# A change to a kernel

A Trainium2 kernel in raw Bass. Each change is traced through the code before it is run; then its result is given, and at the end why.

## The inputs

From the reference program:

~~~python
kernel_name = 'mk_gnn_preln_d2_gnn_r16_b816f7'
~~~

The reference program's inputs, by name, type and shape:

~~~text
x: float32 [6250, 128]
src: int32 [206250]
dst: int32 [206250]
L0_gnn_W_enc: float32 [128, 128]
L0_gnn_b_enc: float32 [128]
L0_gnn_msg_W1: float32 [2, 128, 256]
L0_gnn_msg_b1: float32 [2, 128]
L0_gnn_msg_W2: float32 [2, 128, 128]
L0_gnn_msg_b2: float32 [2, 128]
L0_gnn_upd_W: float32 [2, 128, 256]
L0_gnn_upd_b: float32 [2, 128]
L0_gnn_ln_g: float32 [2, 128]
L0_gnn_ln_b: float32 [2, 128]
L0_gnn_W_out: float32 [128, 128]
L0_gnn_b_out: float32 [128]
L1_gnn_Wl: float32 [3, 128, 128]
L1_gnn_bl: float32 [3, 128]
L1_gnn_Wr: float32 [3, 128, 128]
~~~

## The kernel

This version passes the check below. Parts that the changes do not touch are left out, as marked.

~~~python
from contextlib import ExitStack
import concourse.bass as bass
from concourse import mybir
F32 = mybir.dt.float32
BF16 = mybir.dt.bfloat16
I32 = mybir.dt.int32
ALU = mybir.AluOpType
ACT = mybir.ActivationFunctionType
AX = mybir.AxisListType.X
N = 6250
E = 206250
D = 128
P = 125
NT = N // P
ET = E // P
PAIRS = ET // 2
L0 = 2
L1 = 3
EPS = 1e-5
PARTS = 3
ROW = PARTS * D
W = D + 1
CELL = 128
GROUP = 4
PAIRED = NT // 2
BODY = 2 * NT // GROUP
FIRST = [0, NT // GROUP]
LAST = [(NT - 1) // GROUP, BODY - 1]
RING = 5
CHUNKS = [(0, 3)] + [(g, 2) for g in range(3, BODY, 2)]
OWN = [0, 5]
PAY = 2 * NT + 2
SAMPLE = 33
COLS = 36
WIN = 128 * COLS
RG = 4
RK = COLS // RG
FOLD = NT // 4 * 2
MAGIC = 1.5 * 2.0 ** 23
assert RG * RK == COLS and ET % SAMPLE == 0 and sum(n for _, n in CHUNKS) == BODY and len(CHUNKS) % 2 == 0 and BODY % RING == 0
assert NT * P == N and ET * P == E and NT % 2 == 0 and ET % 2 == 0
ENC, MSG, UPD_H, UPD_M, OUT, LIN_L, LIN_R = 0, 1, 5, 7, 9, 10, 13
NW = 16
B_ENC, B_1, B_UPD, LN_G, LN_B, B_OUT, B_LIN = 0, 1, 3, 5, 7, 9, 10
NB = 13
LOADS = NW + 2 * L0 + NB
STAGES = ["enc", "ab0", "upd0", "ab1", "upd1", "out", "lin0", "lin1", "lin2"]
PB = 5
STAGE0 = {name: PB + NT * k for k, name in enumerate(STAGES)}
SPLITS = ["ab0", "ab1"]
EDGE = ["ab0", "ab1", "lin0", "lin1", "lin2"]
AGG_STAGES = ["upd0", "upd1", "lin0", "lin1", "lin2"]
TB = 10
NB_LOOPS = NT // TB
assert NB_LOOPS * TB == NT and TB % 2 == 0 and TB % PB == 0
class Steps:
    def __init__(self, eng, sem):
        self.eng, self.sem, self.base, self.k, self.i, self.per = eng, sem, 0, 0, None, 0
    def now(self):
        return self.base + self.k if self.i is None else self.i * self.per + (self.base + self.k)
    def did(self, ins):
        ins.then_inc(self.sem, 1)
        self.k += 1
        return self.now()
    def after(self, value):
        self.eng.wait_ge(self.sem, value)
    def last(self):
        self.after(self.now())
    def enter(self, i, per):
        self.base, self.k, self.i, self.per = self.base + self.k, 0, i, per
    def leave(self, times):
        assert self.k == self.per, (self.k, self.per)
        self.base, self.k, self.i = self.base + times * self.per, 0, None
def build(nc, x, src, dst, W_enc, b_enc, msg_W1, msg_b1, msg_W2, msg_b2, upd_W, upd_b, ln_g, ln_b,
          W_out, b_out, Wl, bl, Wr, out):
    with ExitStack() as ctx:
        def sb(name, shape, dt=F32):
            return ctx.enter_context(nc.sbuf_tensor(name, shape, dt))
        def sem(name):
            return ctx.enter_context(nc.semaphore(name))
        table_dram = [nc.dram_tensor(f"table_{n}", [N, ROW], BF16, kind="Internal").ap() for n in "ab"]
        sums_dram = [nc.dram_tensor(f"sums_{u}", [N + P, W], F32, kind="Internal").ap() for u in range(2)]
        slots_dram = nc.dram_tensor("slots_turned", [PAIRED, 2, 2 * NT, CELL], BF16, kind="Internal").ap()
        Hf = sb("Hf", [128, (NT + 1) * D])
        Hs = Hf[0:P, :].rearrange("p (t d) -> p t d", d=D)
        H = Hs[:, 1:NT + 1, :]
        AGGf = sb("AGGf", [128, (NT + 1) * W])
        AGGs = AGGf[0:P, :].rearrange("p (t d) -> p t d", d=W)
        AGG = AGGs[:, 1:NT + 1, :]
        selfs = sb("selfs", [128, NT + 1])
        half = NT * ROW // 2
        tabf = sb("tabf", [128, 2 * half])
        TAB = tabf[0:P, :].bitcast(BF16).rearrange("p (n t c d) -> p n t c d", n=2, t=NT, c=PARTS)
        wnat = tabf[:, 0:(NW + L0) * D].rearrange("p (w d) -> p w d", d=D)
        AGG1 = tabf[0:P, 0:NT * W].rearrange("p (t d) -> p t d", d=W)
        X = tabf[0:P, half:half + NT * D].rearrange("p (t d) -> p t d", d=D)
        wT = sb("wT", [D, NW, D])
        wM = sb("wM", [D, L0, D])
        bias = sb("bias", [P, NB, D])
        b2col = sb("b2col", [D, L0])
        b2upd = sb("b2upd", [P, L0, D])
        abias = sb("abias", [P, L0, 2, D])
        ident = sb("ident", [128, 128])
        before = sb("before", [P, P])
# ... lines 105 to 111 left out
        sq = sb("sq", [P, NT])
        degc = sb("degc", [P, NT])
        invdeg = sb("invdeg", [P, NT])
        ones_bf = sb("ones_bf", [128, 128], BF16)
        ident_bf = sb("ident_bf", [128, 128], BF16)
        below_bf = sb("below_bf", [128, 128], BF16)
        col1 = sb("col1", [128, 128], BF16)
        row1 = sb("row1", [128, 1])
        tilec = sb("tilec", [128, 2, NT + 2])
        junk = sb("junk", [P, 1])
        zrow = sb("zrow", [P, W])
        slots = sb("slots", [128, 2, NT + 1, NT], BF16)
        lo = sb("lo", [1, NT + 2])
        loi = sb("loi", [1, NT + 2], I32)
        placed = sb("placed", [128, 2])
        missing = sb("missing", [1, 2])
        missingi = sb("missingi", [1, 1], I32)
        arena_words = 11790
        arena = sb("arena", [128, arena_words])
        def carver(memory, words):
            at = [0]
            def carve(shape, dt=F32):
                n = 1
                for k in shape[1:]:
                    n *= k
                size = (n + 1) // 2 if dt == BF16 else n
                a = memory[0:shape[0], at[0]:at[0] + size]
                at[0] += size
                assert at[0] <= words, (at[0], words)
                if dt != F32:
                    a = a.bitcast(dt)[:, 0:n]
                dims = " ".join(f"d{k}" for k in range(1, len(shape)))
                return a.rearrange(f"p ({dims}) -> p {dims}", **{f"d{k}": shape[k] for k in range(1, len(shape))})
            return carve
        carve = carver(arena, arena_words)
        tile_in = carve([P, PB, 2, D])
        hT = carve([128, 2, 2, 128])
        raw = carve([P, PB, 2, D])
        rest = carve([P, PB, 2, D])
        tmp = carve([P, PB, 2, D])
        carve = carver(arena, arena_words)
        srci = carve([P, ET], I32)
        dsti = carve([P, ET], I32)
# ... lines 155 to 159 left out
        same = carve([P, 2, P])
        earlier = carve([P, 2, P])
        nearl = carve([P, 2])
        wsel = carve([P, 2, 2])
        rows = carve([P, 2, 2, PARTS, D], BF16)
        part = carve([P, 2, 2, D])
        msum = carve([P, 2, W])
        msg = carve([P, 2, W])
        carve = carver(arena, arena_words)
        slist = [carve([P, 2, n * GROUP * CELL], BF16) for _, n in (CHUNKS[0], CHUNKS[1])]
        toN = carve([P, RING, 2, GROUP * CELL], BF16)
        toE = carve([128, RING, GROUP, 126], BF16)
        mparts = carve([128, RING, GROUP, ROW + 2], BF16)
        mrest = carve([128, 2, GROUP, D])
        cur = carve([P, 2, ROW], BF16)
        curS = carve([128, 2 * NT, 2], BF16)
        carve = carver(arena, arena_words)
        oneE = carve([128, RING, GROUP, 2, 126], BF16)
        cells = carve([P, RING, GROUP, 126], BF16)
        curS2 = carve([128, 2 * NT, 2, 2], BF16)
        carve = carver(Hf, NT * D)
        one_cell = carve([128, 2, COLS, NT], BF16)
        payload = carve([128, 2, COLS, PAY], BF16)
        carve = carver(AGGf, NT * W)
        one_slot = carve([128, COLS, CELL], BF16)
        ranks_bf = carve([128, 2, RG, RK * NT], BF16)
        prod = carve([128, COLS, NT], BF16)
        carve = carver(Hf, NT * D)
        dstl = carve([P, ET], I32)
        samp = carve([P, NT])
        less = carve([P, NT + 1, NT])
        nless = carve([P, NT + 1])
        carve = carver(arena, arena_words)
        win = carve([128, 2, 2, COLS], I32)
        node = carve([128, 2, 2, COLS])
        off1 = carve([128, 2, 2, COLS])
        srct = carve([128, 2, 3, COLS])
        inside = carve([128, 2, 2, COLS])
        q1 = carve([128, 2, COLS, 2], BF16)
# ... lines 199 to 217 left out
        psum = ctx.enter_context(nc.psum_tensor("psum", [128, 8, 512], F32))
        bank = [psum[:, k, :] for k in range(8)]
        psRank = psum[:, 0:RG, 0:RK * NT]
        psTot, psSlot, psTurn, psCount = bank[4], bank[5], bank[6], bank[7]
        psMsg, psA = [bank[1]] + bank[4:8], bank[2:4]
        psT = [bank[0], bank[1]]
        psO = bank[2:2 + PB]
# ... lines 225 to 245 left out
        s_dve = sem("vector_step")
# ... lines 247 to 250 left out
        s_tab = sem("linear_table_ready")
# ... lines 252 to 291 left out
        o_dve = sem("sort_vector_step")
        o_fill = sem("sort_fill_counted")
        o_sum = sem("sort_fill_summed")
        o_flag = sem("sort_flag_ready")
        f_list = [sem(f"cells_slot_list_loaded{b}") for b in range(2)]
        f_cur = [sem(f"cells_tile_rows_copied{u}") for u in range(2)]
        f_own = sem("cells_tile_slots_copied")
        f_one = sem("cells_count_column_set")
        f_toN = sem("cells_node_onehots_ready")
        f_toE = sem("cells_slot_onehots_ready")
        f_gat = sem("cells_rows_gathered")
        f_hi = sem("cells_high_part_ready")
        f_rest = sem("cells_rest_ready")
        f_mid = sem("cells_middle_part_ready")
        f_lo = sem("cells_low_part_ready")
        f_sca = sem("cells_messages_summed")
        f_add = sem("cells_part_added")
        f_agg = sem("cells_aggregate_copied")
        l_own = sem("linear_tile_slots_copied")
        l_from = sem("linear_onehots_ready")
        l_C = sem("linear_counts_ready")
        l_Cc = sem("linear_counts_copied")
        l_sum = sem("linear_rows_summed")
        l_add = sem("linear_part_added")
        l_agg = sem("linear_aggregate_copied")
        def hold(eng, name, s, value):
            eng.wait_ge(s, value)
            eng.sem_inc(gate[name], 1)
        def load_flag(eng):
            eng.wait_ge(o_flag, 1)
            return eng.value_load(missingi[0:1, 0:1], min_val=0, max_val=1)
        def edge_sp(sp, k, miss):
            with sp.If(miss < 1):
                if k < L0:
                    cells_sp(sp, k)
            with sp.If(miss > 0):
                general_sp(sp, k)
        def edge_pool(pool, k, miss):
            with pool.If(miss < 1):
                cells_pool(pool, k) if k < L0 else linear_pool(pool, k - L0)
            with pool.If(miss > 0):
                general_pool(pool, k)
        def edge_pe(pe, k, miss):
            with pe.If(miss < 1):
                cells_pe(pe, k) if k < L0 else linear_pe(pe, k - L0)
            with pe.If(miss > 0):
                general_pe(pe, k)
        def edge_act(act, k, miss):
            with act.If(miss < 1):
                cells_act(act, k) if k < L0 else linear_act(act, k - L0)
            with act.If(miss > 0):
                general_act(act, k)
        def edge_dve(dve, step, k, miss):
            with dve.If(miss < 1):
                cells_dve(dve, k) if k < L0 else counts_dve(dve, k - L0)
            with dve.If(miss > 0):
                general_dve(dve, step, k)
        def pairs(a):
            return a.rearrange("p c (n e) -> p c n e", e=2)
        def columns(numbers, width, count):
            a = numbers[:, 0:width].rearrange("p (o n e) -> p o n e", o=1, e=2)
            return a.to_broadcast([128, count, width // 2, 2])
        def along(values, width):
            c = values.shape[1]
            return values.rearrange("p c (o e) -> p c o e", o=1).to_broadcast([128, c, width // 2, 2])
        def twice(a):
            return a.rearrange("p (t o) -> p t o", o=1).to_broadcast([128, COLS, 2])
        def sort_sp(sp):
            sp.dma_start(dstl, dst.rearrange("(p t) -> p t", p=P)).then_inc(o_dst, 16)
            sp.wait_ge(o_lo, 1)
            def window(t, u):
                start = sp.value_load(loi[0:1, t], min_val=0, max_val=E - WIN)
                for n, ends in enumerate((src, dst)):
                    sp.dma_start(win[:, u, n, :], ends[bass.ds(start, WIN)].rearrange("(p t) -> p t", p=128)
                                 ).then_inc(o_win[u], 16)
            window(slice(0, 1), 0)
            with sp.Fori(0, NT // 2) as i:
                for u in range(2):
                    sp.wait_ge(o_read, i * 2 + (u + 2))
                    window(bass.ds(i * 2 + (u + 1), 1), 1 - u)
        def sort_pool(pool):
            with pool.Fori(0, NT // 2) as i:
                for u in range(2):
                    hold(pool, "pool", o_pay, i * 2 + (u + 3))
                    hold(pool, "pool", o_perm, i * 2 + (u + 1))
                    pool.tensor_tensor(payload[:, u, :, NT:2 * NT], one_cell[:, u],
                                       pay[:, u, :].rearrange("p (t o) -> p t o", o=1).to_broadcast([128, COLS, NT]),
                                       ALU.mult).then_inc(o_mul, 1)
# ... lines 380 to 402 left out
            def fill(n, u):
                pe.wait_ge(o_slot, n + 3)
                pe.wait_ge(o_mul, n + 3)
                pe.wait_ge(o_mulv, n + 3)
                pe.wait_ge(o_S, n + 2)
                for t in range(COLS):
                    m = pe.matmul(psSlot[:, 0:PAY], one_slot[:, t, :], payload[:, u, t, :], start=t == 0, stop=t == COLS - 1)
                m.then_inc(o_perm, 1)
                pe.wait_ge(o_ST, n + 2)
                pe.wait_ge(o_S, n + 3)
                pe.transpose(psTurn[0:2 * NT, 0:CELL // 2].bitcast(BF16), Sb[:, u, :], ident_bf[:]).then_inc(o_turn, 1)
# ... lines 414 to 422 left out
        def sort_act(act):
            def totals(n, u):
                act.wait_ge(o_tot, n + 3)
                act.wait_ge(o_rank, n + 2)
                act.copy(rtot[:, u], psTot[:, 0:RG * NT].rearrange("p (g c) -> p g c", g=RG)).then_inc(o_totc, 1)
            def copy_ranks(n, u):
                act.wait_ge(o_rank, n + 3)
                act.wait_ge(o_prod, n + 1)
                act.copy(ranks_bf[:, u], psRank).then_inc(o_rkc, 1)
            totals(0, 0)
            copy_ranks(0, 0)
            with act.Fori(0, NT // 2) as i:
                for u in range(2):
# ... lines 436 to 440 left out
                    act.copy(selfs[:, bass.ds(i * 2 + (u + 1), 1)], psSlot[:, 2 * NT:2 * NT + 1])
                    act.copy(Sb[:, u, :], psSlot[:, 0:2 * NT]).then_inc(o_S, 1)
                    act.wait_ge(o_turn, i * 2 + (u + 3))
                    act.wait_ge(o_store[u], i * 32 + 32)
                    act.copy(STb[:, u, :], psTurn[0:2 * NT, 0:CELL // 2].bitcast(BF16)).then_inc(o_ST, 1)
                    act.wait_ge(o_ST, i * 2 + (u + 3))
                    for n in range(2):
# ... lines 448 to 451 left out
        def sort_dve(dve):
# ... lines 453 to 540 left out
            dve.tensor_scalar(missingi[:], missing[:, 0:1], 0.0, None, ALU.is_gt).then_inc(o_flag, 1)
        def group_done(i, k, pos, extra=0):
            return i * BODY + (BODY + k * (PAIRED * BODY + extra) + pos + 1)
        def before_it(i, k, pos, buffers, extra=0):
            at = pos % BODY
            last = at - buffers if at >= buffers else max(q for q in range(BODY) if q % buffers == at) - BODY
            return group_done(i, k, pos - at + last, extra)
        def cell(pos, c):
            return divmod(pos % BODY * GROUP + c, NT)
        def add_parts(i, k, u):
            return i * 4 + (k * (4 * PAIRED + 2) + (2 if u == 0 else 0) + 1)
        def part_sums(u, p, width):
            return psA[u][0:P, p * D:p * D + width].rearrange("p (o d) -> p o d", o=1)
        def cells_sp(sp, k):
            sp.wait_ge(s_tE, STAGE0[EDGE[k]] + NT)
            for u in range(2):
                sp.wait_ge(o_store[u], 32 + 32 * PAIRED)
            def load(i, pair, tile, c):
                g0, n = CHUNKS[c]
                g1, n1 = CHUNKS[c - 2]
                sp.wait_ge(f_toN, group_done(i, k, g1 + n1 - 1 - (BODY if c < 2 else 0), 3))
                for a in range(2):
                    sp.dma_start(slist[c % 2][:, a, 0:n * GROUP * CELL],
                                 slots_dram[pair, a, g0 * GROUP:(g0 + n) * GROUP, :]
                                 .rearrange("o c e -> o (c e)").to_broadcast([P, n * GROUP * CELL])).then_inc(f_list[c % 2], 16)
                if c in OWN:
                    u = OWN.index(c)
                    sp.wait_ge(f_gat, group_done(i, k, LAST[u] - BODY, 2))
                    sp.dma_start(cur[:, u], TAB[:, 1, tile(u)].rearrange("p o c d -> p (o c d)")).then_inc(f_cur[u], 16)
            with sp.Fori(0, PAIRED) as i:
                for c in range(len(CHUNKS)):
                    load(i, bass.ds(i, 1), lambda u: bass.ds(i * 2 + u, 1), c)
            load(PAIRED, slice(0, 1), lambda u: slice(u, u + 1), 0)
        def cells_pool(pool, k):
            hold(pool, "pool", s_tE, STAGE0[EDGE[k]] + NT)
            pool.memset(mparts[:, :, :, ROW:ROW + 1], 1.0).then_inc(f_one, 1)
            hold(pool, "pool", f_one, k + 1)
            def own_slots(tile, u):
                pool.tensor_copy(curS[:, u * NT:(u + 1) * NT], slots[:, 1, tile, :].rearrange("p o c -> p c o").to_broadcast([128, NT, 2])
                                 ).then_inc(f_own, 1)
# ... lines 581 to 591 left out
        def cells_pe(pe, k):
            def gather(i, pos):
                for u in range(2):
                    if pos % BODY == FIRST[u]:
                        pe.wait_ge(f_cur[u], i * 16 + (k * (PAIRED + 1 - u) + pos // BODY + 1) * 16)
                pe.wait_ge(f_toN, group_done(i, k, pos, 3))
                pe.wait_ge(f_rest, before_it(i, k, pos, RING))
                b = pos % BODY % RING
                for c in range(GROUP):
# ... lines 601 to 608 left out
            def scatter(i, pos):
                pe.wait_ge(f_toE, group_done(i, k, pos, 1))
                pe.wait_ge(f_lo, group_done(i, k, pos))
                for u in range(2):
                    if pos == FIRST[u]:
                        pe.wait_ge(f_agg, i * 2 + (k * (NT + 1) + u + 2))
                for c in range(GROUP):
                    u, t = cell(pos, c)
                    m = pe.matmul(psA[u][0:P, 0:ROW + 1], toE[:, pos % RING, c, 0:P], mparts[:, pos % RING, c, 0:ROW + 1],
                                  start=t == 0, stop=t == NT - 1, skip_group_check=True)
                m.then_inc(f_sca, 1)
# ... lines 620 to 625 left out
        def cells_act(act, k):
            with act.Fori(0, PAIRED) as i:
                def high(pos):
                    act.wait_ge(f_gat, group_done(i, k, pos, 2))
                    act.wait_ge(f_sca, before_it(i, k, pos, RING))
                    act.activation(mparts[:, pos % RING, :, 0:D], psMsg[pos % RING].rearrange("p (c d) -> p c d", d=D), ACT.Relu
                                   ).then_inc(f_hi, 1)
                def middle(pos):
                    act.wait_ge(f_rest, group_done(i, k, pos))
                    act.copy(mparts[:, pos % RING, :, D:2 * D], mrest[:, pos % 2]).then_inc(f_mid, 1)
                for pos in range(BODY):
                    if pos:
                        middle(pos - 1)
                    high(pos)
                middle(BODY - 1)
        def cells_dve(dve, k):
            def by_node(i, pos):
                g = pos % BODY
                c = max(n for n, (g0, _) in enumerate(CHUNKS) if g0 <= g)
                at = (g - CHUNKS[c][0]) * GROUP * CELL
                per = len(CHUNKS) // 2
                n = pos // BODY * per + c // 2
                dve.wait_ge(f_list[c % 2], i * (per * 32) + (k * (PAIRED * per + 1 - c % 2) * 32 + 32 * (n + 1)))
                dve.wait_ge(f_gat, before_it(i, k, pos, RING, 2))
                dve.tensor_scalar(toN[:, g % RING], slist[c % 2][:, :, at:at + GROUP * CELL], row1[0:P, :], None, ALU.is_equal
                                  ).then_inc(f_toN, 1)
            def by_slot(i, pos):
                g = pos % BODY
                for u in range(2):
                    if g == FIRST[u]:
                        dve.wait_ge(f_own, i * 2 + (k * (NT + 1) + pos // BODY * 2 + u + 1))
                dve.wait_ge(f_sca, before_it(i, k, pos, RING))
                dve.tensor_tensor(pairs(toE[:, g % RING]), columns(col1, 126, GROUP),
                                  along(curS[:, g * GROUP:(g + 1) * GROUP], 126), ALU.is_equal).then_inc(f_toE, 1)
            def rest_of(i, pos):
                dve.wait_ge(f_hi, group_done(i, k, pos))
                dve.wait_ge(f_lo, before_it(i, k, pos, 2))
                dve.scalar_tensor_tensor(out=mrest[:, pos % 2], in0=psMsg[pos % RING].rearrange("p (c d) -> p c d", d=D), scalar=0.0,
                                         in1=mparts[:, pos % RING, :, 0:D], op0=ALU.max, op1=ALU.subtract).then_inc(f_rest, 1)
            def sums(i, at, u, pos):
                hold(dve, "dve", f_sca, group_done(i, k, pos))
                add = add_parts(i, k, u)
                dve.tensor_tensor(AGGs[:, at, :], AGGs[:, at, :], part_sums(u, 2, W), ALU.add).then_inc(f_add, 1)
                hold(dve, "dve", f_add, add)
                dve.tensor_tensor(AGGs[:, at, 0:D], AGGs[:, at, 0:D], part_sums(u, 1, D), ALU.add).then_inc(f_add, 1)
                hold(dve, "dve", f_add, add + 1)
                dve.tensor_tensor(AGGs[:, at, 0:D], AGGs[:, at, 0:D], part_sums(u, 0, D), ALU.add).then_inc(f_agg, 1)
            for pos in range(3):
                by_node(0, pos)
            by_slot(0, 0)
            with dve.Fori(0, PAIRED) as i:
                for pos in range(BODY):
                    rest_of(i, pos)
                    by_node(i, pos + 3)
                    by_slot(i, pos + 1)
                    if pos == 2:
                        sums(i, bass.ds(i * 2, 1), 1, -1)
                    if pos == LAST[0] + 3:
                        sums(i, bass.ds(i * 2 + 1, 1), 0, LAST[0])
            sums(PAIRED, slice(NT, NT + 1), 1, -1)
            dve.wait_ge(f_agg, 2 + (NT + 1) * (k + 1))
            dve.sem_inc(s_agg, 1)
        def linear_pool(pool, l):
            hold(pool, "pool", s_tab, (l + 1) * NB_LOOPS)
            def own_slots(tile, u):
                for a in range(2):
                    o = pool.tensor_copy(curS2[:, u * NT:(u + 1) * NT, a, :], slots[:, a, tile, :].rearrange("p o c -> p c o").to_broadcast([128, NT, 2]))
                o.then_inc(l_own, 1)
            own_slots(slice(0, 1), 0)
            with pool.Fori(0, PAIRED) as i:
                hold(pool, "pool", l_from, group_done(i, l, -1, 2))
                own_slots(bass.ds(i * 2 + 1, 1), 1)
                hold(pool, "pool", l_from, group_done(i, l, LAST[0], 2))
                own_slots(bass.ds(i * 2 + 2, 1), 0)
        def linear_pe(pe, l):
            def count(i, pos):
                b = pos % BODY % RING
                pe.wait_ge(l_from, group_done(i, l, pos, 2))
                pe.wait_ge(l_Cc, before_it(i, l, pos, RING))
                for c in range(GROUP):
                    m = pe.matmul(psMsg[b][0:P, c * P:(c + 1) * P], oneE[:, b, c, 0, 0:P], oneE[:, b, c, 1, 0:P],
                                  start=True, stop=True, skip_group_check=True)
                m.then_inc(l_C, 1)
            def total(i, pos):
                pe.wait_ge(l_Cc, group_done(i, l, pos))
                for u in range(2):
                    if pos == FIRST[u]:
                        pe.wait_ge(l_agg, i * 2 + (l * (NT + 1) + u + 2))
                for c in range(GROUP):
                    u, t = cell(pos, c)
                    m = pe.matmul(psA[u][0:P, 0:ROW], cells[:, pos % RING, c, 0:P], TAB[:, 0, t].rearrange("p c d -> p (c d)"),
                                  start=t == 0, stop=t == NT - 1, skip_group_check=True)
                m.then_inc(l_sum, 1)
            for pos in range(2):
                count(0, pos)
            with pe.Fori(0, PAIRED) as i:
                for pos in range(BODY):
                    count(i, pos + 2)
                    total(i, pos)
        def linear_act(act, l):
            with act.Fori(0, PAIRED) as i:
                for pos in range(BODY):
                    act.wait_ge(l_C, group_done(i, l, pos, 2))
                    act.wait_ge(l_sum, before_it(i, l, pos, RING))
                    act.copy(cells[:, pos % RING, :, 0:P], psMsg[pos % RING][0:P, 0:GROUP * P].rearrange("p (c d) -> p c d", d=P)
                             ).then_inc(l_Cc, 1)
        def counts_dve(dve, l):
            def onehots(i, pos):
                for u in range(2):
                    if pos == FIRST[u]:
                        dve.wait_ge(l_own, i * 2 + (l * (NT + 1) + u + 1))
                dve.wait_ge(l_C, before_it(i, l, pos, RING, 2))
                dve.tensor_tensor(pairs(oneE[:, pos % RING].rearrange("p c a n -> p (c a) n")), columns(col1, 126, 2 * GROUP),
                                  along(curS2[:, pos * GROUP:(pos + 1) * GROUP].rearrange("p c a e -> p (c a) e"), 126),
                                  ALU.is_equal).then_inc(l_from, 1)
            def sums(i, at, u, pos):
                hold(dve, "dve", l_sum, group_done(i, l, pos))
                add = add_parts(i, l, u)
                dve.scalar_tensor_tensor(out=AGGs[:, at, 0:D], in0=Hs[:, at, :], scalar=selfs[0:P, at], in1=part_sums(u, 2, D),
                                         op0=ALU.mult, op1=ALU.add).then_inc(l_add, 1)
                hold(dve, "dve", l_add, add)
                dve.tensor_tensor(AGGs[:, at, 0:D], AGGs[:, at, 0:D], part_sums(u, 1, D), ALU.add).then_inc(l_add, 1)
                hold(dve, "dve", l_add, add + 1)
                dve.tensor_tensor(AGGs[:, at, 0:D], AGGs[:, at, 0:D], part_sums(u, 0, D), ALU.add).then_inc(l_agg, 1)
            with dve.Fori(0, PAIRED) as i:
                for pos in range(BODY):
                    onehots(i, pos)
                    if pos == 4:
                        sums(i, bass.ds(i * 2, 1), 1, -1)
                    if pos == LAST[0] + 5:
                        sums(i, bass.ds(i * 2 + 1, 1), 0, LAST[0])
            for pos in range(2):
                onehots(PAIRED, pos)
            sums(PAIRED, slice(NT, NT + 1), 1, -1)
            dve.wait_ge(l_agg, 2 + (NT + 1) * (l + 1))
            dve.sem_inc(s_agg, 1)
        def general_sp(sp, k):
            if k < L0:
                sp.wait_ge(s_tE, STAGE0[EDGE[k]] + NT)
            else:
                sp.wait_ge(s_tab, (k - L0 + 1) * NB_LOOPS)
            sp.dma_start(srci, src.rearrange("(p t) -> p t", p=P)).then_inc(s_e, 16)
            sp.dma_start(dsti, dst.rearrange("(p t) -> p t", p=P)).then_inc(s_e, 16)
            sp.wait_ge(s_const, 1)
            if k:
                sp.wait_ge(g_back, 32 * k)
            for u in range(2):
                sp.dma_start(sums_dram[u][0:N, :].rearrange("(t p) d -> p t d", p=P),
                             zrow[:].rearrange("p (o d) -> p o d", o=1).to_broadcast([P, NT, W])
                             ).then_inc(g_zero, 16)
            tables = 2 if k < L0 else 1
            for n in range(tables):
                sp.dma_start(table_dram[n].rearrange("(t p) d -> p t d", p=P),
                             TAB[:, n].rearrange("p t c d -> p t (c d)")).then_inc(g_tab, 16)
            for u in range(2):
                sp.wait_ge(g_add[k][u], 16 * PAIRS + 16)
            for u, to in enumerate((AGG, AGG1)):
                sp.dma_start(to, sums_dram[u][0:N, :].rearrange("(t p) d -> p t d", p=P)).then_inc(g_back, 16)
        def staged(name):
            return STAGE0[name] + 2 * STAGES.index(name)
        def stage_pool(pool, name, ready, value, source=H):
            base = staged(name)
            hold(pool, "pool", s_tT, base)
            hold(pool, "pool", ready, value)
            with pool.Fori(0, NB_LOOPS) as i:
                for t in range(TB):
                    hold(pool, "pool", s_tT, i * TB + (base + t + 1 - PB))
                    pool.tensor_copy(tile_in[:, t % PB, 0, :], source[:, bass.ds(i * TB + t, 1), :]).then_inc(s_in, 1)
            hold(pool, "pool", s_in, base + NT)
            pool.sem_inc(s_in, 2)
        def general_pool(pool, k):
            hold(pool, "pool", s_e, 32 * (k + 1))
# ... lines 798 to 800 left out
            for u in range(2):
                pool.dma_start(sums_dram[u][N:N + P, :], zrow[:]).then_inc(g_add[k][u], 16)
            tables = 2 if k < L0 else 1
            done = 2 * PAIRS * k + 2
            with pool.Fori(0, PAIRS) as i:
                hold(pool, "pool", g_msg, i * 2 + done)
                hold(pool, "pool", g_widx, i * 2 + done)
# ... lines 808 to 811 left out
                for u in range(2):
                    for n in range(tables):
                        pool.indirect_dma_start(rows[:, u, n].rearrange("p c d -> p (c d)"), None, table_dram[n],
                                                bass.IndirectOffsetOnAxis(ap=(sidx, didx)[n][:, u:u + 1], axis=0)
                                                ).then_inc(g_rows[k][u], 16)
                for u in range(2):
# ... lines 818 to 824 left out
            def turn(i, t):
                u = t % 2
                pe.wait_ge(s_in, i * TB + (base_in + t + 1))
                m = pe.transpose(psT[u][:, 0:P], tile_in[:, t % PB, 0, :], ident[0:P, 0:P])
                if name in AGG_STAGES:
                    pe.wait_ge(s_agg_in, i * TB + (AGG_STAGES.index(name) * (NT + 1) + t + 1))
                    m = pe.transpose(psT[u][:, 128:128 + P], tile_in[:, t % PB, 1, :], ident[0:P, 0:P])
                m.then_inc(s_tT, 1)
            def multiply(i, t):
                u = t % 2
                pe.wait_ge(s_tC, i * TB + (base + t + 1))
                pe.wait_ge(used, i * TB + (base_used + t + 1 - PB))
                for n, (which, rhs, at, stop) in enumerate(products):
                    start = n == 0 or products[n - 1][3]
                    m = pe.matmul(psO[t % PB][0:P, at:at + rhs.shape[1]], hT[:, u, which, 0:P], rhs, start=start, stop=stop)
                m.then_inc(s_tO, 1)
# ... lines 841 to 847 left out
        def general_pe(pe, k):
            done = 2 * PAIRS * k + 2
            with pe.Fori(0, PAIRS) as i:
                for u in range(2):
                    pe.wait_ge(g_drep, i * 2 + (u - 1 + done))
                    pe.wait_ge(g_same, i * 2 + done)
                    pe.transpose(psD[u][0:P, 0:P], drep[:, u, :], ident[0:P, 0:P]).then_inc(g_dT, 1)
                for u in range(2):
                    pe.wait_ge(g_same, i * 2 + (u + 1 + done))
                    pe.wait_ge(g_msg, i * 2 + (u + 1 + done))
                    pe.wait_ge(g_cp, i * 2 + done)
                    pe.matmul(psM[u][0:P, 0:W], same[:, u, :], msg[:, u, :], start=True, stop=True).then_inc(g_sum, 1)
        def norm_act(act, n):
            act.wait_ge(s_var, n + 1)
            act.activation(std[:], var[:], ACT.Sqrt, bias=eps[:]).then_inc(s_std, 1)
        def stage_act(act, name, split=None):
# ... lines 864 to 868 left out
            with act.Fori(0, NB_LOOPS) as i:
                def copy(t):
                    act.wait_ge(s_tT, i * TB + (base_in + t + 1))
                    act.wait_ge(s_tO, i * TB + (base + t - 1))
                    act.copy(hT[:, t % 2, 0:n, 0:P], psT[t % 2][:, 0:n * 128].rearrange("k (n p) -> k n p", n=n)[:, :, 0:P]
                             ).then_inc(s_tC, 1)
                def high(t):
                    hold(act, "act", s_raw, i * TB + (PB + t + 1 + split * NT))
                    act.copy(TAB[:, :, bass.ds(i * TB + t, 1), 0, :], raw[:, t % PB].rearrange("p n (o d) -> p n o d", o=1)).then_inc(s_hi, 1)
                def middle(t):
                    hold(act, "act", s_rest, i * TB + (t + 1 + split * NT))
                    act.copy(TAB[:, :, bass.ds(i * TB + t, 1), 1, :], rest[:, t % PB].rearrange("p n (o d) -> p n o d", o=1)).then_inc(s_mid, 1)
                def stage(t):
                    act.copy(tile_in[:, t % PB, 1, :], AGG[:, bass.ds(i * TB + t, 1), 0:D]).then_inc(s_agg_in, 1)
                for t in range(TB):
                    if n == 2:
# ... lines 885 to 903 left out
        def general_act(act, k):
            done = 2 * PAIRS * k + 2
            with act.Fori(0, PAIRS) as i:
                for u in range(2):
                    act.wait_ge(g_sum, i * 2 + (u + 1 + done))
                    act.wait_ge(g_add[k][u], i * 16 + 16)
                    act.copy(msum[:, u, :], psM[u][0:P, 0:W]).then_inc(g_cp, 1)
        def norm_dve(dve, step, n, source, to, l=None):
            even, odd = stats[:, :, 0:3], stats[:, :, 3:6]
# ... lines 913 to 934 left out
        def split_dve(dve, l):
            base, done = STAGE0[f"ab{l}"], l * NT
            dve.tensor_copy(AGG[:, :, D], selfs[0:P, 1:NT + 1])
            with dve.Fori(0, NB_LOOPS) as i:
                for t in range(TB + 3):
                    if t >= 3:
# ... lines 941 to 945 left out
                        dve.tensor_tensor(TAB[:, :, bass.ds(i * TB + r, 1), 2, :], rest[:, u].rearrange("p n (o d) -> p n o d", o=1),
                                          TAB[:, :, bass.ds(i * TB + r, 1), 1, :], ALU.subtract).then_inc(s_tE, 1)
                    if t < TB:
                        u = t % PB
# ... lines 950 to 952 left out
                    if 1 <= t <= TB:
# ... lines 954 to 957 left out
                        dve.tensor_tensor(rest[:, u].rearrange("p n (o d) -> p n o d", o=1), raw[:, u].rearrange("p n (o d) -> p n o d", o=1),
                                          TAB[:, :, bass.ds(i * TB + r, 1), 0, :], ALU.subtract).then_inc(s_rest, 1)
        def update_dve(dve, step, l):
            base = STAGE0[f"upd{l}"]
# ... lines 962 to 1013 left out
        def table_act(act, l):
            for c in range(NB_LOOPS + 1):
                if c < NB_LOOPS:
                    act.wait_ge(s_relu, l * NB_LOOPS + c + 1)
                    act.copy(TAB[:, 0, c * TB:(c + 1) * TB, 0, :], H[:, c * TB:(c + 1) * TB, :]).then_inc(s_hi, 1)
                if c >= 1:
                    at = slice((c - 1) * TB, c * TB)
                    act.wait_ge(s_rest, 2 * NT + l * NB_LOOPS + c)
                    act.copy(TAB[:, 0, at, 1, :], AGG[:, at, 0:D]).then_inc(s_mid, 1)
        def table_dve(dve, step, l):
            step.last()
            done = 2 * NT + l * NB_LOOPS
            for c in range(NB_LOOPS + 2):
# ... lines 1027 to 1029 left out
                if 1 <= c <= NB_LOOPS:
                    at = slice((c - 1) * TB, c * TB)
                    dve.wait_ge(s_relu, l * NB_LOOPS + c)
                    dve.wait_ge(s_hi, done + c)
                    dve.tensor_tensor(AGG[:, at, 0:D], H[:, at, :], TAB[:, 0, at, 0, :], ALU.subtract).then_inc(s_rest, 1)
                if c >= 2:
                    at = slice((c - 2) * TB, (c - 1) * TB)
                    dve.wait_ge(s_rest, done + c - 1)
                    dve.wait_ge(s_mid, done + c - 1)
                    dve.tensor_tensor(TAB[:, 0, at, 2, :], AGG[:, at, 0:D], TAB[:, 0, at, 1, :], ALU.subtract).then_inc(s_tab, 1)
        def general_dve(dve, step, k):
            tables = 2 if k < L0 else 1
# ... lines 1042 to 1091 left out
        def _(sp):
# ... lines 1093 to 1105 left out
            for k, b in enumerate(rows_of):
                loads.append((bias[:, k, :], b.rearrange("(o d) -> o d", o=1).to_broadcast([P, D])))
            assert len(loads) == LOADS
            for to, fr in loads:
                sp.dma_start(to, fr).then_inc(s_w, 16)
# ... lines 1111 to 1122 left out
        def _(pool):
# ... lines 1124 to 1140 left out
            pool.tensor_copy(junk[:], junki).then_inc(s_pset, 1)
            pool.affine_select(out=ident[:], in_=ident[:], compare_op=ALU.not_equal, fill=1.0, base=0,
                               pattern=[[-1, 128]], channel_multiplier=1).then_inc(s_pset, 1)
            pool.affine_select(out=before[:], in_=ones[0:P, 0:P], compare_op=ALU.is_gt, fill=0.0, base=0,
                               pattern=[[-1, P]], channel_multiplier=1).then_inc(s_pset, 1)
            pool.wait_ge(s_pset, 18)
            pool.tensor_copy(ident_bf[:], ident[:]).then_inc(s_pset, 1)
            pool.wait_ge(s_pset, 19)
            pool.sem_inc(s_const, 1)
            for empty in (s_in, s_tT, s_tC, s_tO, s_tE, s_raw):
                pool.sem_inc(empty, PB)
            for empty in (g_msg, g_widx, g_same, g_cp, g_sum,
                          o_read, o_tot, o_totc, o_rank, o_rkc, o_prod, o_pay, o_mul, o_mulv, o_slot, o_perm, o_S, o_turn, o_ST, o_cell, f_agg, l_agg):
                pool.sem_inc(empty, 2)
            for empty in (f_toN, f_toE, f_gat, f_hi, f_rest, f_mid, f_lo, f_sca, l_from, l_C, l_Cc, l_sum):
                pool.sem_inc(empty, BODY)
            for stored in o_store:
                pool.sem_inc(stored, 32)
            pool.memset(slots[:, :, NT, :], 0.0)
            pool.memset(selfs[:, 0:1], 0.0)
            sort_pool(pool)
            miss = load_flag(pool)
            stage_pool(pool, "enc", s_h, 1, X)
            for l in range(L0):
                if l == 0:
                    stage_pool(pool, "ab0", s_tE, STAGE0["enc"] + NT)
                else:
                    stage_pool(pool, f"ab{l}", s_h, l + 1)
                edge_pool(pool, l, miss)
                stage_pool(pool, f"upd{l}", s_agg, l + 1)
            stage_pool(pool, "out", s_h, L0 + 1)
            for l in range(L1):
                edge_pool(pool, L0 + l, miss)
                stage_pool(pool, f"lin{l}", s_agg, L0 + l + 1)
        @block.tensor
        def _(pe):
            pe.wait_ge(s_w, 16 * LOADS)
# ... lines 1178 to 1201 left out
        def _(act):
            act.wait_ge(s_const, 1)
            norm_act(act, 0)
            for w in range(NW):
                act.wait_ge(s_wT, w + 1)
                act.copy(wT[:, w, :], psT[w % 2][:, 0:D]).then_inc(s_wTc, 1)
            for l in range(L0):
                act.wait_ge(s_comp, l + 1)
                act.copy(wM[:, l, :], psO[l][:, 0:D]).then_inc(s_compc, 1)
                act.copy(b2upd[:, l, :], psO[l][0:P, D:2 * D]).then_inc(s_compc, 1)
            sort_act(act)
            miss = load_flag(act)
# ... lines 1214 to 1226 left out
        def _(dve):
# ... lines 1228 to 1281 left out
            for l in range(L1):
                table_dve(dve, step, l)
                dve.wait_ge(s_tab, (l + 1) * NB_LOOPS)
                edge_dve(dve, gstep, L0 + l, miss)
                linear_dve(dve, step, l)
_INS = ["x", "src", "dst", "L0_gnn_W_enc", "L0_gnn_b_enc", "L0_gnn_msg_W1", "L0_gnn_msg_b1", "L0_gnn_msg_W2",
        "L0_gnn_msg_b2", "L0_gnn_upd_W", "L0_gnn_upd_b", "L0_gnn_ln_g", "L0_gnn_ln_b", "L0_gnn_W_out",
        "L0_gnn_b_out", "L1_gnn_Wl", "L1_gnn_bl", "L1_gnn_Wr"]
def kernel(**inputs):
# ... lines 1291 to 1295 left out
    for name in _INS:
        a = np.ascontiguousarray(inputs[name])
        arrays[f"in_{name}"] = a
        args.append(nc.dram_tensor(f"in_{name}", a.shape, mybir.dt.from_np(a.dtype), kind="ExternalInput").ap())
    args.append(nc.dram_tensor("out_0", (N, D), F32, kind="ExternalOutput").ap())
# ... lines 1301 to 1303 left out
~~~

## The check

Each version is built for the chip and then run in the instruction-level simulator with its race detector on. The run must end, and the outputs must be finite and agree with the reference within bounds. A version can fail by a data race, a semaphore race, a deadlock, NaN or inf, wrong values, a read of memory that it has not written, or a refusal by the build. The simulator fills memory that was never written with NaN and refuses most reads of bytes that still belong to an earlier tile.

## Change 1, to the kernel above

~~~diff
--- before.py
+++ after.py
@@ -29,6 +29,7 @@
 RING = 5
 CHUNKS = [(0, 3)] + [(g, 2) for g in range(3, BODY, 2)]
 OWN = [0, 5]
+KEPT = 5
 PAY = 2 * NT + 2
 SAMPLE = 33
 COLS = 36
@@ -80,6 +81,7 @@
             return ctx.enter_context(nc.semaphore(name))
         table_dram = [nc.dram_tensor(f"table_{n}", [N, ROW], BF16, kind="Internal").ap() for n in "ab"]
         sums_dram = [nc.dram_tensor(f"sums_{u}", [N + P, W], F32, kind="Internal").ap() for u in range(2)]
+        cells_dram = nc.dram_tensor("cells_kept", [PAIRED, BODY // KEPT, 128, KEPT * GROUP * 126], BF16, kind="Internal").ap()
         slots_dram = nc.dram_tensor("slots_turned", [PAIRED, 2, 2 * NT, CELL], BF16, kind="Internal").ap()
         Hf = sb("Hf", [128, (NT + 1) * D])
         Hs = Hf[0:P, :].rearrange("p (t d) -> p t d", d=D)
@@ -127,6 +129,7 @@
         missing = sb("missing", [1, 2])
         missingi = sb("missingi", [1, 1], I32)
         arena_words = 11790
+        STAGE_WORDS = PB * 2 * D * 4 + 4 * 128
         arena = sb("arena", [128, arena_words])
         def carver(memory, words):
             at = [0]
@@ -175,8 +178,13 @@
         curS = carve([128, 2 * NT, 2], BF16)
         carve = carver(arena, arena_words)
         oneE = carve([128, RING, GROUP, 2, 126], BF16)
-        cells = carve([P, RING, GROUP, 126], BF16)
+        cells = carve([128, RING, GROUP, 126], BF16)
         curS2 = carve([128, 2 * NT, 2, 2], BF16)
+        kept_words = KEPT * GROUP * 126 // 2
+        kept_at = [tabf[:, half + NT * D + n * kept_words:half + NT * D + (n + 1) * kept_words] for n in range(2)] \
+            + [arena[:, STAGE_WORDS + n * kept_words:STAGE_WORDS + (n + 1) * kept_words] for n in range(BODY // KEPT - 2)]
+        kept = [a.bitcast(BF16).rearrange("p (g c e) -> p g c e", g=KEPT, c=GROUP) for a in kept_at]
+        assert half + NT * D + 2 * kept_words <= 2 * half and STAGE_WORDS + (BODY // KEPT - 2) * kept_words <= arena_words
         carve = carver(Hf, NT * D)
         one_cell = carve([128, 2, COLS, NT], BF16)
         payload = carve([128, 2, COLS, PAY], BF16)
@@ -307,6 +315,7 @@
         f_sca = sem("cells_messages_summed")
         f_add = sem("cells_part_added")
         f_agg = sem("cells_aggregate_copied")
+        l_clear = sem("linear_spare_rows_cleared")
         l_own = sem("linear_tile_slots_copied")
         l_from = sem("linear_onehots_ready")
         l_C = sem("linear_counts_ready")
@@ -314,6 +323,8 @@
         l_sum = sem("linear_rows_summed")
         l_add = sem("linear_part_added")
         l_agg = sem("linear_aggregate_copied")
+        l_keep = [sem(f"linear_counts_stored{b}") for b in range(RING)]
+        l_load = [sem(f"linear_counts_loaded{n}") for n in range(BODY // KEPT)]
         def hold(eng, name, s, value):
             eng.wait_ge(s, value)
             eng.sem_inc(gate[name], 1)
@@ -322,8 +333,7 @@
             return eng.value_load(missingi[0:1, 0:1], min_val=0, max_val=1)
         def edge_sp(sp, k, miss):
             with sp.If(miss < 1):
-                if k < L0:
-                    cells_sp(sp, k)
+                cells_sp(sp, k) if k < L0 else linear_sp(sp, k - L0)
             with sp.If(miss > 0):
                 general_sp(sp, k)
         def edge_pool(pool, k, miss):
@@ -685,7 +695,27 @@
             sums(PAIRED, slice(NT, NT + 1), 1, -1)
             dve.wait_ge(f_agg, 2 + (NT + 1) * (k + 1))
             dve.sem_inc(s_agg, 1)
+        def linear_sp(sp, l):
+            if l == 0:
+                with sp.Fori(0, PAIRED) as i:
+                    for pos in range(BODY):
+                        n, g = divmod(pos, KEPT)
+                        sp.wait_ge(l_Cc, group_done(i, 0, pos))
+                        sp.dma_start(cells_dram[bass.ds(i, 1), n, :, g * GROUP * 126:(g + 1) * GROUP * 126].rearrange("o p e -> (o p) e"),
+                                     cells[:, pos % RING].rearrange("p c e -> p (c e)")).then_inc(l_keep[pos % RING], 16)
+                for kept_slot in l_keep:
+                    sp.wait_ge(kept_slot, 16 + 16 * (PAIRED * BODY // RING))
+                return
+            with sp.Fori(0, PAIRED) as i:
+                for n in range(BODY // KEPT):
+                    sp.wait_ge(l_sum, group_done(i, l, (n + 1) * KEPT - 1 - BODY))
+                    sp.dma_start(kept[n].rearrange("p g c e -> p (g c e)"),
+                                 cells_dram[bass.ds(i, 1), n].rearrange("o p e -> (o p) e")).then_inc(l_load[n], 16)
         def linear_pool(pool, l):
+            if l:
+                return
+            pool.memset(cells[96:128], 0.0).then_inc(l_clear, 1)
+            hold(pool, "pool", l_clear, 1)
             hold(pool, "pool", s_tab, (l + 1) * NB_LOOPS)
             def own_slots(tile, u):
                 for a in range(2):
@@ -707,27 +737,38 @@
                                   start=True, stop=True, skip_group_check=True)
                 m.then_inc(l_C, 1)
             def total(i, pos):
-                pe.wait_ge(l_Cc, group_done(i, l, pos))
+                n, g = divmod(pos, KEPT)
+                if l:
+                    pe.wait_ge(l_load[n], i * 16 + (16 * PAIRED * (l - 1) + 16))
+                else:
+                    pe.wait_ge(l_Cc, group_done(i, 0, pos))
                 for u in range(2):
                     if pos == FIRST[u]:
                         pe.wait_ge(l_agg, i * 2 + (l * (NT + 1) + u + 2))
                 for c in range(GROUP):
                     u, t = cell(pos, c)
-                    m = pe.matmul(psA[u][0:P, 0:ROW], cells[:, pos % RING, c, 0:P], TAB[:, 0, t].rearrange("p c d -> p (c d)"),
+                    held = kept[n][0:P, g, c, 0:P] if l else cells[0:P, pos % RING, c, 0:P]
+                    m = pe.matmul(psA[u][0:P, 0:ROW], held, TAB[:, 0, t].rearrange("p c d -> p (c d)"),
                                   start=t == 0, stop=t == NT - 1, skip_group_check=True)
                 m.then_inc(l_sum, 1)
-            for pos in range(2):
-                count(0, pos)
+            if l == 0:
+                for pos in range(2):
+                    count(0, pos)
             with pe.Fori(0, PAIRED) as i:
                 for pos in range(BODY):
-                    count(i, pos + 2)
+                    if l == 0:
+                        count(i, pos + 2)
                     total(i, pos)
         def linear_act(act, l):
+            if l:
+                return
+            act.wait_ge(l_clear, 1)
             with act.Fori(0, PAIRED) as i:
                 for pos in range(BODY):
                     act.wait_ge(l_C, group_done(i, l, pos, 2))
                     act.wait_ge(l_sum, before_it(i, l, pos, RING))
-                    act.copy(cells[:, pos % RING, :, 0:P], psMsg[pos % RING][0:P, 0:GROUP * P].rearrange("p (c d) -> p c d", d=P)
+                    act.wait_ge(l_keep[pos % RING], i * (16 * BODY // RING) + (16 * (pos // RING) + 16))
+                    act.copy(cells[0:P, pos % RING, :, 0:P], psMsg[pos % RING][0:P, 0:GROUP * P].rearrange("p (c d) -> p c d", d=P)
                              ).then_inc(l_Cc, 1)
         def counts_dve(dve, l):
             def onehots(i, pos):
@@ -749,13 +790,15 @@
                 dve.tensor_tensor(AGGs[:, at, 0:D], AGGs[:, at, 0:D], part_sums(u, 0, D), ALU.add).then_inc(l_agg, 1)
             with dve.Fori(0, PAIRED) as i:
                 for pos in range(BODY):
-                    onehots(i, pos)
+                    if l == 0:
+                        onehots(i, pos)
                     if pos == 4:
                         sums(i, bass.ds(i * 2, 1), 1, -1)
                     if pos == LAST[0] + 5:
                         sums(i, bass.ds(i * 2 + 1, 1), 0, LAST[0])
-            for pos in range(2):
-                onehots(PAIRED, pos)
+            if l == 0:
+                for pos in range(2):
+                    onehots(PAIRED, pos)
             sums(PAIRED, slice(NT, NT + 1), 1, -1)
             dve.wait_ge(l_agg, 2 + (NT + 1) * (l + 1))
             dve.sem_inc(s_agg, 1)
@@ -1156,6 +1199,8 @@
                 pool.sem_inc(empty, BODY)
             for stored in o_store:
                 pool.sem_inc(stored, 32)
+            for stored in l_keep:
+                pool.sem_inc(stored, 16)
             pool.memset(slots[:, :, NT, :], 0.0)
             pool.memset(selfs[:, 0:1], 0.0)
             sort_pool(pool)
~~~

### Trace

1. Hunks in order.
- `KEPT = 5`; DRAM `cells_dram` [25, 5, 128, 2520] BF16; `STAGE_WORDS`.
- `cells` grows from P to 128 partitions. `kept[0..1]` lie in `tabf`, `kept[2..4]` in `arena`.
- Semaphores `l_clear`, five `l_keep`, five `l_load`.
- `edge_sp` calls new `linear_sp`: layer 0 stores `cells`, layers 1 and 2 load `kept`.
- `linear_pool` returns for l > 0, and clears `cells[96:128]` at l = 0.
- `linear_pe` drops `count` for l > 0; `total` reads `kept` behind `l_load`.
- `linear_act` returns for l > 0; at l = 0 it waits for `l_clear` and `l_keep`.
- `counts_dve` drops `onehots` for l > 0.
- The pool start raises each `l_keep` by 16.

2. Placement. half = 50*384/2 = 9600 and kept_words = 5*4*126/2 = 1260. `kept[0]` takes tabf words 16000 to 17260, and `kept[1]` takes 17260 to 18520, below 19200. These lie in `TAB[:, 1]`, past `X`, and the linear layers read only `TAB[:, 0]`. STAGE_WORDS = 5120 + 512 = 5632, which equals tile_in 1280 + hT 512 + raw 1280 + rest 1280 + tmp 1280. The arena parts take 5632 to 9412, below 11790. `oneE` takes 0 to 2520, `cells` 2520 to 3780 and `curS2` 3780 to 3980. There is no overlap with `kept`.

3. Shapes and operands of the DMAs. The store takes `cells[:, b]`, [128, 504], to a DRAM slice [1, 128, 504] folded to [128, 504]. The load moves [128, 2520] both ways. All are BF16, so no cast is asked of the SP queue. `cells[96:128]` starts on partition 96, and the memset is in SBUF. Both operands of the new matmul are BF16 on partitions 0 to 124.

4. Are all stored bytes written? `act.copy` writes columns 0 to 124 on partitions 0 to 124, and the memset covers partitions 96 to 127. Column 125 on partitions 0 to 95 keeps older arena bytes. Words from 2560 on were written earlier as `toN`, and words 2520 to 2560 as `slist[1]`. So the bytes have been written, and the matmul takes `0:P`, which leaves column 125 out.

5. Store counts. Each `l_keep` starts at 16. ACT at i = 0, pos 0 wants 16; at pos 5 it wants 32, so the first store of slot 0 has landed; at i = 12, pos 7 it wants 960 + 16 + 16 = 992, which is 16 + 61 stores, and pos 7 is the 62nd use of slot 2. At i = 24, pos 24 it wants 1920 + 64 + 16 = 2000, which is 16 + 124 stores. SP finally wants 16 + 16*125 = 2016. Only one store per semaphore is in flight. The DRAM reads follow all 2016 counts on SP, which is the completion wait that the Trainium skill's DMA page requires.

6. Load counts. For l = 1, i = 0, n = 0 the wait is `l_sum` >= 25 + 625 - 21 + 1 = 630; n = 4 gives 650, the total after layer 0. `kept` has no reader in layer 0, so an early load there harms nothing. For l = 2, n = 0 the value is 1255, exactly `total(24, 4)` of layer 1. At i = 12, l = 1, n = 2 it is 300 + 25 + 625 - 11 + 1 = 940, which is `total(11, 14)`. PE wants `l_load` 16 at the first trip of l = 1, 400 at its last, 416 at l = 2's first and 800 at its last. The counts agree with one load per n and trip.

7. The memset of `cells` now stands before `hold(pool, "pool", s_tab, ...)`. Could it touch words 2520 to 3780 while the "out" stage uses `raw` or `rest`? The earlier cells phase is behind `s_agg` and `s_h`. Whether the "out" stage on DVE uses those buffers is in left-out lines, so this stays undecided.

8. PSUM accumulators. At l > 0 `sums` still waits for `l_sum`: i = 0, pos -1 gives 650 for l = 1, already reached. `total(0, 12)` writes bank 3 only at `l_agg` >= 51 + 3 = 54, after the dummy sum of tile 0. The normal rotation inside the loop holds.

9. Which waits left with `count` on PE? One is `pe.wait_ge(l_from, group_done(i, l, pos, 2))`, which now runs only at l = 0. Its increment came from `onehots` on DVE, issued after `table_dve(dve, step, l)` and `dve.wait_ge(s_tab, (l + 1) * NB_LOOPS)`. Through it, and through `l_C` and `l_Cc`, PE learned that `TAB[:, 0]` of this layer was complete. What replaces it at l = 1?

10. `total(0, 0)` at l = 1 waits for two things. `l_load[0]` >= 16 comes from SP, whose only waits are the stores of layer 0 and `l_sum` >= 630. `l_agg` >= 51 + 0 + 2 = 53 is met by initial 2 plus the 51 sums of layer 0. Both can be met before the lin0 stage finishes. Neither `linear_sp` nor the new `linear_pe` waits for `s_tab`, and `edge_pe` adds only the branch.

11. The data in question is `TAB[:, 0, t]`, the moving operand of `total`. For layer 1, `table_act` writes parts 0 and 1 for tiles 0 to 49, and `table_dve` writes part 2 with `then_inc(s_tab, 1)`, which must reach 2*5 = 10. PE has already run layer 0 and the lin0 stage, so its last multiply can be issued while DVE still reads that result, updates `H` and starts the tables. The first `total` then reads TAB tiles 0 to 3 while ACT and DVE rewrite them. No printed wait joins the two sides.

12. Could an earlier printed wait rescue it? The lin0 stage waits on PE for tile inputs, `s_tC` and `used`, which concern lin0, not the tables built after it. `l_agg` comes from sums before those tables. The PE block and the tail of `stage_pe` are partly left out and could hold a wait on `s_tab`; nothing printed shows one, and `dve.wait_ge(s_tab, ...)` before `edge_dve` fits a design where DVE alone passed that fact on through `l_from`.

13. There is a second effect of the same loss. `psA[0]` is bank 2, which is also `psO[0]`. `multiply(4, t)` with t = 5 puts tile 45 of lin0 in bank 2, and `total(0, 0)` writes bank 2 next. `multiply(4, 5)` waits for earlier readers of that slot, but the read of tile 45 itself is ordered before `total` by no printed wait. The Trainium skill's PSUM page says that engines sharing a bank and quadrant must be kept apart by a semaphore. DVE formerly supplied that too, because `onehots` followed the finished stage.

14. Weighing. The store and load counts, space and shapes close. The early memset is only possible trouble. The missing order between the table writers and PE's first `total` of layer 1 comes first and holds on every schedule as printed: a race on `TAB[:, 0]`, with bank 2 beside it. Stale values would follow, but the race detector should report first. The remaining doubt is a PE wait in the left-out lines. The forecast is a data race.

Verdict before the run: it fails with a data race (chance of passing: 22 in 100).

### Result

The version failed with a data race.

~~~text
PsumBankConflict: PSUM bank conflict (core 0): PE WRITE(psum) and the earlier DVE READ(psum) both use PSUM bank 2, partitions 0-31, and nothing orders them: the earlier instruction is DVE instruction #7676 and engine PE is only synchronized with DVE instructions through #7674.
Prior Instruction I-14607 : DVE TensorScalarPtr out=[dt.float32@Hf_set:R[DVE_tmp_14605][[6528, 125], [1, 128]]] in=[dt.float32@psum_set+1024:[[4096, 125], [1, 128]], dt.float32@invdeg_set:R[DVE_tmp_14610][[50, 125], [1, 1]], dt.float32@arena_set+4352:[[11790, 125], [1, 128]]] op0=AluOpType.mult reverse0=False op1=AluOpType.add reverse1=False apply_transpose=False is_tensor_scalar_addr=False is_scalar_tensor_tensor=True is_tensor_tensor_scan=False negate_second_output=False  update:S[vector_step]++1
Current Instruction I-7020 :  PE Matmult wait:S[linear_aggregate_copied]>=R[PE_tmp_7017] out=[dt.float32@psum_set+1024:[[4096, 125], [1, 384]]] in=[dt.bfloat16@tabf_set:[[38400, 125], [1, 384]], dt.bfloat16@tabf_set+32000:[[38400, 125], [1, 125]]] start_tensor_calc=True stop_tensor_calc=False tile_size=(128, 128) tile_position=(0, 0) 
~~~

## Trying a fix

Step 13 found this: PE's I-7020 writes bank 2 while reading `kept[0]` (BF16 offset 32000), knowing DVE only through #7674, and #7676 still reads bank 2. Steps 9 to 11 name the loss. `linear_pe` needs the `s_tab` wait, which also covers `TAB[:, 0]`.

~~~diff
--- before.py
+++ after.py
@@ -755,4 +755,6 @@
                 for pos in range(2):
                     count(0, pos)
+            if l:
+                pe.wait_ge(s_tab, (l + 1) * NB_LOOPS)
             with pe.Fori(0, PAIRED) as i:
                 for pos in range(BODY):
~~~

`table_dve` begins with `step.last()`, so its five `s_tab` increments follow the read in #7676, and each also follows ACT's table copies. PE then waits for 10 and 15 before any `total`. The tables need nothing from `total` of the same layer, so no cycle arises. The remaining risk is a second fault in layers 1 or 2, likely in left-out stage lines; the store, load and `l_agg` counts close. Chance of passing: 85 in 100.

The patched version passed the check.

The run confirms that ordering PE behind `s_tab` clears the reported conflict, in the simulator alone since the patched version was not run on a chip. It cures the fault and gives up only an early start of `total` before the tables of layers 1 and 2 are done; `linear_sp` may still load early. That `step.last()` covers the reported read rests on left-out lines. The early memset of step 7 was not tested alone.

## Why change 1 failed

The deciding rule stands on the Trainium skill's PSUM page: two different engines that use one bank and quadrant must be ordered, whatever columns they touch. Before the change, `onehots` gave that order, since DVE issued it behind the `s_tab` wait and PE's `count` waited for `l_from`. On a chip the page gives `PSUM_COLLISION` and mostly wrong data where the two accesses meet in time. By the code, `total` could also overwrite the product in bank 2 before DVE reads it, or read stale tables.

The trace in hindsight. The forecast of a data race was right. Steps 9, 10 and 13 decided it: 25 + 625 - 21 + 1 = 630 and 51 + 2 = 53 recount, and tile 45 falls in bank 2 since 45 % 5 = 0. Step 14 is false in its ranking: it put the tables first, "with bank 2 beside it", while the run reported bank 2 and not `TAB[:, 0]`. Step 12 left room for a wait in left-out lines; the result shows that none there covered the read. Step 7 left the memset of `cells` open; the patched version keeps it unchanged and passes, which settles it for the simulator only.

To carry over. When a change drops a wait or a whole semaphore chain, list what else it ordered and find what still orders each: here the completed tables and the previous stage's last reads of the PSUM banks that the accumulators share.
